# A change to a kernel

A Trainium2 kernel in raw Bass for eight cores. Each change is traced through the code before it is run; then its result is given, and at the end why.

## The inputs

From the reference program:

~~~python
kernel_name = 'mk_seq_postln_d1_jaxref_1024_541b17'
~~~

The reference program's inputs, by name, type and shape, before any split over the cores:

~~~text
L0_attn_x: float32 [8, 2048, 1024]
L0_attn_ln1_g: float32 [1024]
L0_attn_ln1_b: float32 [1024]
L0_attn_Wk: float32 [1024, 1024]
L0_attn_Wv: float32 [1024, 1024]
L0_attn_Wr: float32 [1024, 1024]
L0_attn_Wo: float32 [1024, 1024]
L0_attn_time_decay: float32 [1024]
L0_attn_time_first: float32 [1024]
L0_attn_mix_k: float32 [1024]
L0_attn_mix_v: float32 [1024]
L0_attn_mix_r: float32 [1024]
L0_attn_ln2_g: float32 [1024]
L0_attn_ln2_b: float32 [1024]
L0_attn_Wfk: float32 [1024, 4096]
L0_attn_Wfv: float32 [4096, 1024]
L0_attn_Wfr: float32 [1024, 1024]
L0_ffn_W_experts: float32 [8, 1024, 1024]
L0_ffn_b_experts: float32 [8, 1024]
L0_ffn_W_router: float32 [8, 1024]
L0_ffn_b_router: float32 [8]
~~~

## The kernel

This version passes the check below. Parts that the changes do not touch are left out, as marked.

~~~python
import numpy as np
import concourse.bass as bass
import concourse.mybir as mybir
from concourse.bass_utils import run_bass_kernel_spmd
F32 = mybir.dt.float32
BF16 = mybir.dt.bfloat16
I32 = mybir.dt.int32
U32 = mybir.dt.uint32
ALU = mybir.AluOpType
ACT = mybir.ActivationFunctionType
AX = mybir.AxisListType
D = 1024
NT = 8
L = 2048
C = 512
NC = L // C
NG = L // 128
F = 4096
E = 8
LNEPS = 1e-5
WKVEPS = 1e-8
ACT_SET_LN_EXP = 6
HT = 22
NTILE = 2 * HT
GA = 12
NA = 6
ROWW = 1552
XBO = 1024
XBW = ROWW - XBO
XGR = 6
XTR = 3
YOR = 5
NW = 5 * NC
def build_nc():
    nc = bass.Bass("TRN2", target_bir_lowering=False)
    def din(name, shape):
        return nc.dram_tensor(name, shape, F32, kind="ExternalInput").ap()
    def dint(name, shape, dt):
        return nc.dram_tensor(name, shape, dt, kind="Internal").ap()
    x_h = din("x", [L, D])
    Wk_h = din("Wk", [D, D])
    Wv_h = din("Wv", [D, D])
    Wr_h = din("Wr", [D, D])
    Wo_h = din("Wo", [D, D])
    Wfk_h = din("Wfk", [D, F])
    Wfv_h = din("Wfv", [F, D])
    Wfr_h = din("Wfr", [D, D])
    WexpT_h = din("WexpT", [E, D, D])
    cols_h = din("cols", [128, 9 * NT])
    wrt_h = din("wrt", [128, NT * E])
    bexp_h = din("b_experts", [E, D])
    brouter_h = din("b_router", [1, E])
    out_h = nc.dram_tensor("out", [L, D], F32, kind="ExternalOutput").ap()
    x2_hbm = dint("x2_hbm", [L, D], F32)
    z2_hbm = dint("z2_hbm", [L, D], BF16)
    row_hbm = dint("row_hbm", [L, ROWW], F32)
    xb_hbm = dint("xb_hbm", [L, XBW], F32)
    y_hbm = dint("y_hbm", [L, D], F32)
    wfk_b = dint("wfk_b", [D, F], BF16)
    wfv_b = dint("wfv_b", [F, D], BF16)
    wfr_b = dint("wfr_b", [D, D], BF16)
    wexp_b = dint("wexp_b", [E, D, D], BF16)
    MB = 17536
    CAP = 211808
    A0 = 12288
    cur = [0]
    def size_of(shape, dtype):
        return int(np.prod(shape[1:])) * (2 if dtype == BF16 else 4)
    def const_at(name, shape, dtype):
        off = cur[0]
        cur[0] = (off + size_of(shape, dtype) + 31) & ~31
        assert cur[0] <= A0, (name, cur[0])
        return nc.alloc_sbuf_tensor_at(name, shape, dtype, offset=MB + off)
    def at(name, shape, dtype, off):
        assert A0 + off + size_of(shape, dtype) <= CAP, (name, off)
        return nc.alloc_sbuf_tensor_at(name, shape, dtype, offset=MB + A0 + off)
# ... lines 77 to 84 left out
    ident_f = const_at("ident_f", [128, 128], F32)
    ident_b = const_at("ident_b", [128, 128], BF16)
    tri_b = const_at("tri_b", [128, 128], BF16)
    ones_b = const_at("ones_b", [128, 128], BF16)
# ... lines 89 to 92 left out
    carB = const_at("carB", [128, NT], F32)
    st = [const_at(f"st{i}", [128, 12], F32) for i in range(2)]
    mv = [const_at(f"mv{i}", [128, 2], F32) for i in range(2)]
    ngm = [const_at(f"ngm{i}", [128, 1], F32) for i in range(2)]
    rs = [const_at(f"rs{i}", [128, 2], F32) for i in range(2)]
    st2 = [const_at(f"stb{i}", [128, 12], F32) for i in range(2)]
    mv2 = [const_at(f"mvb{i}", [128, 2], F32) for i in range(2)]
# ... lines 100 to 148 left out
    tok_f = const_at("tok_f", [128, HT], F32)
    tok_u = [const_at(f"tok_u{r}", [128, HT], U32) for r in range(2)]
    g1, b1, g2, b2, mk, mvv, mr, td, tf = [cols[:, i * NT:(i + 1) * NT] for i in range(9)]
    Wk_sb = at("Wk_sb", [128, NT * D], BF16, 0)
# ... lines 153 to 160 left out
    XP = C + 2
# ... lines 162 to 169 left out
    xw = [at(f"xw{i}", [128, D], F32, 186400 + 4096 * i) for i in range(2)]
    z2 = [at(f"z2{i}", [128, D], BF16, 194592 + 2048 * i) for i in range(2)]
    Wfv_s = [at(f"Wfv_s{h}", [128, 32 * C], BF16, 32768 * h) for h in range(2)]
    wring = [at("wr0", [128, NT * D], BF16, 65536), at("wr1", [128, NT * D], BF16, 90112)]
    ym = at("ym", [128, NT * C], BF16, 81920)
    z2in = at("z2in", [128, 4 * D], BF16, 106496)
    yn = at("yn", [128, NT * XP], BF16, 114688)
    rr = [at(f"rr{i}", [128, D], BF16, 122912 + 2048 * i) for i in range(4)]
    kk = [at(f"kk{j}", [128, C], BF16, 131104 + 1024 * j) for j in range(32)]
    RB4 = 4 * ROWW
    x3 = [at(f"x3_{i}", [128, ROWW], F32, 163872 + RB4 * i) for i in range(4)]
    x3b = [t.bitcast(BF16)[:, 2 * XBO + 32:2 * ROWW] for t in x3]
    t1 = [at(f"t1_{i}", [128, C], F32, 188704 + 2048 * i) for i in range(2)]
    rrt = t1 + [at("rrt2", [128, C], F32, 192800)]
    xh = t1
    x3T = at("x3T", [128, D], F32, 194848)
    Wxp = [at(f"Wxp{k}", [128, E * D], BF16, 16384 * k) for k in range(NT)]
    KORD = [4, 5, 6, 0, 1, 2, 3, 7]
    XGO = [131104 + RB4 * i for i in range(4)] + [163872, 163872 + RB4]
    xr_ = [at(f"xrow{i}", [128, ROWW], F32, o) for i, o in enumerate(XGO)]
    xg = [t.bitcast(BF16)[:, 2 * XBO + 32:2 * ROWW] for t in xr_]
    xgT = [at(f"xgT{i}", [128, D], BF16, 131104 + 4 * RB4 + 2048 * i) for i in range(XTR)]
    yo = [at(f"yo{i}", [128, D], F32, o) for i, o in enumerate((188704, 192800, 176288, 180384, 184480))]
    bank = [nc.alloc_psum_tensor(f"bank{i}", [128, 512], F32) for i in range(8)]
    Tb = [bank[i].bitcast(BF16) for i in range(2)]
    Tf = [bank[0], bank[1]]
    KB, VB, RB, WB = bank[2], bank[3], bank[4], [bank[6], bank[7]]
    KKB, RRB, FB = [bank[2], bank[3]], [bank[4], bank[5]], [bank[6], bank[7]]
    YB = [[bank[2 + 2 * i], bank[3 + 2 * i]] for i in range(3)]
    def yb(t):
        return YB[2 * (t % 2)] if t < NA else YB[(1, 0, 2)[(t - NA) % 3]]
    def sem(name):
        return nc.alloc_semaphore(name)
    col_ld, wrt_ld, br_ld, bexp_ld = sem("col_ld"), sem("wrt_ld"), sem("br_ld"), sem("bexp_ld")
    const, cdve, ewc = sem("const"), sem("cdve"), sem("ewc")
    wk_ld = [sem(f"wk_ld{h}") for h in range(2)]
    wv_ld = [sem(f"wv_ld{h}") for h in range(2)]
    wr_ld = [sem(f"wr_ld{h}") for h in range(2)]
    wo_ld = sem("wo_ld")
    wfk_ca = [sem(f"wfk_ca{q}") for q in range(4)]
    wfv_ca = [sem(f"wfv_ca{q}") for q in range(4)]
# ... lines 211 to 221 left out
    wev, bn2, z2s = sem("wev"), sem("bn2"), sem("z2s")
    ring_ld = [sem(f"ring_ld{i}") for i in range(2)]
    wfv_ld = [sem(f"wfv_ld{q}") for q in range(4)]
    z2in_ld = sem("z2in_ld")
    s_ld = [sem(f"s_ld{i}") for i in range(4)]
    xh_ld = [sem(f"xh_ld{i}") for i in range(2)]
    ynz, yms, xas = sem("ynz"), sem("yms"), sem("xas")
    kkmm, relu, sq = sem("kkmm"), sem("relu"), sem("sq")
    rrmm, rre, rrs = sem("rrmm"), sem("rre"), sem("rrs")
    ffmm, ffe, x3a, bn3, x3n, x3c = sem("ffmm"), sem("ffe"), sem("x3a"), sem("bn3"), sem("x3n"), sem("x3c")
    row_st = [sem(f"row_st{i}") for i in range(4)]
    lgm, negs, exs = sem("lgm"), sem("negs"), sem("exs")
    rwds, rwtm, rwts, biasm, biase = (
        sem("rwds"), sem("rwtm"), sem("rwts"), sem("biasm"), sem("biase"))
    cums, ohqs, mtm, mts = sem("cums"), sem("ohqs"), sem("mtm"), sem("mts")
    cntm, sels, selm, idxs = sem("cntm"), sem("sels"), sem("selm"), sem("idxs")
    wx_ld = [sem(f"wx_ld{k}") for k in range(NT)]
    xg_ld = [sem(f"xg_ld{i}") for i in range(XGR)]
    yg_ld = [sem(f"yg_ld{i}") for i in range(XGR)]
    xtp, xte, pmm, yev, bn4, lno = sem("xtp"), sem("xte"), sem("pmm"), sem("yev"), sem("bn4"), sem("lno")
    y_st = [sem(f"y_st{i}") for i in range(YOR)]
    o_st = [sem(f"o_st{i}") for i in range(YOR)]
    def rows_of(h, g):
        return h[g * 128:(g + 1) * 128, :]
    def xtile(g):
        return xr[g - 2] if g in (2, 3) else xl[g % 2]
    def xtile_ld(g):
        return (xl_ld[g], 16) if g < 4 else (xl_ld[g % 2], 16 * (g // 2))
    def xnc(d, o, w):
        return xn[:, d * XP + o: d * XP + o + w]
    def ync(d, o, w):
        return yn[:, d * XP + o: d * XP + o + w]
    def blk(t, d):
        return t[:, d * C:(d + 1) * C]
    def wq(t, kt, o, w):
        return t[:, kt * D + o: kt * D + o + w]
    def halves(t, h):
        return t[:, h * C:(h + 1) * C]
    def u_ff(c, d):
        if c == 0:
            return 32 + d
        return 24 + 16 * c + (d if d < 6 else d + 2)
    def u_rt(g, h):
        c, i = g // 4, g % 4
        if c == NC - 1:
            return 40 + 16 * c + 2 * i + h
        return 40 + 16 * c + (6 if i == 0 else 8 + 2 * i) + h
    FFORD = [[(k // 2, k % 2) for k in range(8)]] * (NC - 1) + [
        [(0, 0), (0, 1), (1, 0), (1, 1), (2, 0), (3, 0), (2, 1), (3, 1)]]
    def ff_k(c, k):
        i, h = FFORD[c][k]
        return 4 * c + i, h
    def stages(c, idx):
        if c == NC - 1:
            return [(idx - o, 4 * c + i) for i, o in enumerate((2, 4, 7, 8)) if 0 <= idx - o <= 5]
        out = []
        for i in range(3, -1, -1):
            pos = idx - 2 * i - 2
            if 0 <= pos <= 6 and pos != 3:
                out.append((pos if pos < 3 else pos - 1, 4 * c + i))
        return out
    def lg_bank(g):
        return FB[0] if g < 12 and g % 4 > 1 else KKB[0]
    def mt_bank(g):
        if g == NG - 1:
            return RRB[1], 256
        return FB[1] if g < 12 and g % 4 else KKB[1], 0
    def attn_t(c, d):
        lo = 2 if c == 0 else 0
        if c + 1 < NC and lo <= d < lo + 4:
            return [(c + 1, 2 * (d - lo)), (c + 1, 2 * (d - lo) + 1)]
        return []
    def attn_mix(c, d):
        if c + 1 == NC:
            return []
        if c == 0:
            return [[], [], [0], [1, 2], [3, 4], [5], [6], [7]][d]
        return [[0], [1], [2], [3], [4], [5], [6, 7], []][d]
# ... lines 300 to 303 left out
    def sq_src(h, off, w, n):
        return bass.AP(h.tensor, off, [[w, 128], [128 * w, NT], [1, n]])
    def sq_dst(t, o, n):
        return bass.AP(t, o, [[NT * D, 128], [D, NT], [1, n]])
    def load_xl(e, g):
        if g > 5:
            e.wait_ge(zs, g - 1)
        elif g > 3:
            e.wait_ge(zs, g - 3)
        e.dma_start(xtile(g)[:], rows_of(x_h, g)).then_inc(xtile_ld(g)[0], 16)
    def load_xr(e, g):
        if g > 1:
            e.wait_ge(wev, 2 * (g - 1))
        else:
            e.wait_ge(zs, 3 + g)
        e.dma_start(xr[g % 2][:], rows_of(x_h, g)).then_inc(xr_ld[g % 2], 16)
    def store_x2(e, g):
        e.wait_ge(wev, 2 * (g + 1))
        e.dma_start(rows_of(x2_hbm, g), xw[g % 2][:]).then_inc(x2_st[g % 2], 16)
    def store_z2(e, g):
        e.wait_ge(z2s, g + 1)
        e.dma_start(rows_of(z2_hbm, g), z2[g % 2][:]).then_inc(z2_st[g % 2], 16)
    def load_wfv(e, q, h):
        e.dma_start(bass.AP(Wfv_s[h], q * 8 * C, [[32 * C, 128], [C, 8], [1, C]]),
                    bass.AP(wfv_b.tensor, q * 8 * 128 * D + h * C, [[D, 128], [128 * D, 8], [1, C]])
                    ).then_inc(wfv_ld[q], 16)
# ... lines 330 to 376 left out
    def load_ring(e, w):
# ... lines 378 to 387 left out
        else:
            e.wait_ge(wfr_ca, 16)
            src = sq_src(wfr_b, 0, D, D)
        e.dma_start(sq_dst(wring[w % 2], 0, D), src).then_inc(ring_ld[w % 2], 16)
    def load_s(e, g):
        if g > 3:
            e.wait_ge(row_st[g % 4], 32 * (g // 4))
        e.wait_ge(x2_st[g % 2], 16 * (g // 2 + 1))
        e.dma_start(x3[g % 4][:, 0:D], rows_of(x2_hbm, g)).then_inc(s_ld[g % 4], 16)
    def load_xh(e, g):
        if g % 4 == 0 and g:
            e.wait_ge(x3a, 2 * g)
        for h in range(2):
            n = 2 * g + h
            if n > 1:
                e.wait_ge(xas, n - 1)
            e.dma_start(xh[h][:], x_h[g * 128:(g + 1) * 128, h * C:(h + 1) * C]).then_inc(xh_ld[h], 16)
    def store_row(e, g):
        e.wait_ge(biase, 2 * (g + 1))
        e.dma_start(rows_of(row_hbm, g), x3[g % 4][:]).then_inc(row_st[g % 4], 16)
        e.dma_start(rows_of(xb_hbm, g), x3[g % 4][:, XBO:ROWW]).then_inc(row_st[g % 4], 16)
    def load_z2in(e, c):
        e.wait_ge(tp, u_ff(c - 1, 7) + 1)
        for i in range(2):
            e.wait_ge(z2_st[i], 16 * 2 * (c + 1))
        e.dma_start(bass.AP(z2in, 0, [[4 * D, 128], [D, 4], [1, D]]),
                    bass.AP(z2_hbm.tensor, c * C * D, [[D, 128], [128 * D, 4], [1, D]])).then_inc(z2in_ld, 16)
# ... lines 415 to 440 left out
                load_plane(e, 7, 0, E // 2)
            if c + 1 < NC:
                store_row(e, 4 * c)
    def load_plane(e, k, lo, hi):
        e.dma_start(bass.AP(Wxp[k], lo * D, [[E * D, 128], [D, hi - lo], [1, D]]),
                    bass.AP(wexp_b.tensor, lo * D * D + k * 128 * D, [[D, 128], [D * D, hi - lo], [1, D]])
                    ).then_inc(wx_ld[k], 16)
    def moe_sync(e):
        e.wait_ge(ffmm, 30)
        for k in range(2):
            load_plane(e, k, 0, E)
        e.wait_ge(ffmm, 32)
        for k in range(2, 4):
            load_plane(e, k, 0, E)
        e.wait_ge(ffe, 32)
        load_plane(e, 7, E // 2, E)
        for g in range(12, 16):
            store_row(e, g)
        for i in range(YOR):
            e.wait_ge(o_st[i], 16 * sum(1 for t in range(HT, NTILE) if t % YOR == i))
    def pe_attn_t(e, c, d):
        n = 8 * c + d
        if d == 0:
            e.wait_ge(zs, 4 * (c + 1))
        if n > 1:
            e.wait_ge(te, n - 1)
        for i in range(4):
            m = e.transpose(Tb[n % 2][:, i * 128:(i + 1) * 128], z[i][:, d * 128:(d + 1) * 128], ident_b[:])
        m.then_inc(tp, 1)
    def pe_ff_t(e, c, d):
        n = u_ff(c, d)
        if d == 0:
            e.wait_ge(z2in_ld, 16 * (c + 1))
        e.wait_ge(te, n - 1)
        for i in range(4):
            m = e.transpose(Tb[n % 2][:, i * 128:(i + 1) * 128], z2in[:, i * D + d * 128: i * D + d * 128 + 128],
                            ident_b[:])
        m.then_inc(tp, 1)
    def pe_group(e, out, lhs, rhs, n, s, ready=None):
        for kt in range(n):
            if ready is not None:
                e.wait_ge(ready, kt + 1)
            m = e.matmul(out, lhs(kt), rhs(kt), start=(kt == 0), stop=(kt == n - 1))
        m.then_inc(s, 1)
    def pe_wo(e, c, d):
        n = 8 * c + d
        i, h = d // 2, d % 2
        if d == 0:
            e.wait_ge(ws, 8 * (c + 1))
            if c == 0:
                e.wait_ge(wo_ld, 16)
        if n > 1:
            e.wait_ge(wev, n - 1)
        pe_group(e, WB[h][:], lambda kt: wr_[c % 2][:, kt * C + i * 128: kt * C + i * 128 + 128],
                 lambda kt: wq(Wo_sb, kt, h * C, C), NT, womm)
    def pe_attention(e):
        for d in range(NT):
            pe_attn_t(e, 0, d)
        for c in range(NC):
            par = c % 2
            for d in range(NT):
# ... lines 502 to 506 left out
                if n:
                    e.wait_ge(eks, n)
                pe_group(e, KB[:], lambda kt: wq(Wk_sb, kt, d * 128, 128), lambda kt: blk(xm_k[par], kt), NT, kmm,
                         mixk if n == 0 else None)
                if c == 0 and d % 4 == 0:
                    e.wait_ge(wv_ld[d // 4], 16)
# ... lines 513 to 588 left out
    def pe_ff(e):
        for c in range(NC):
# ... lines 591 to 621 left out
            for k in range(8):
                n = 8 * c + k
                i, h = k // 2, k % 2
                if n > 1:
                    e.wait_ge(rre, n - 1)
                pe_group(e, RRB[h][:], lambda kt: ync(kt, 1 + i * 128, 128), lambda kt: wq(wring[w % 2], kt, h * C, C),
                         NT, rrmm)
            for k in range(8):
# ... lines 630 to 643 left out
                for s, g in stages(c, k):
                    pe_stage(e, s, g)
                if c == NC - 1 and k == 0:
                    pe_select_a(e)
    def pe_select_a(e):
        e.wait_ge(sels, 1)
        e.wait_ge(mts, GA)
        e.wait_ge(rre, 32)
        e.matmul(RRB[1][:, 48:48 + NA], mtab[:, 0:128], sel_a[:], start=True, stop=True)
        e.matmul(RRB[1][0:1, 56:56 + NA], ecol[:], sel_a[:], start=True, stop=True).then_inc(selm, 1)
    def pe_select_b(e):
        e.wait_ge(sels, 2)
        e.wait_ge(mts, NG)
        e.matmul(RRB[1][:, 64:64 + HT - NA], mtab[:, 0:128], sel_0[:], start=True, stop=True)
        e.matmul(RRB[1][:, 88:88 + HT], mtab[:, 128:256], sel_1[:], start=True, stop=True)
        e.matmul(RRB[1][0:1, 256:256 + HT - NA], ecol[:], sel_0[:], start=True, stop=True)
        e.matmul(RRB[1][0:1, 288:288 + HT], ecol[:], sel_1[:], start=True, stop=True).then_inc(selm, 1)
    def pe_xt(e, t):
        e.wait_ge(xg_ld[t % XGR], 16 * (t // XGR + 1))
        if t > 1:
            e.wait_ge(xte, t - 1)
        for kt in range(NT):
            m = e.transpose(Tb[t % 2][:, kt * 128:(kt + 1) * 128], xg[t % XGR][:, kt * 128:(kt + 1) * 128], ident_b[:])
        m.then_inc(xtp, 1)
    def pe_tile(e, t):
        e.wait_ge(xte, t + 1)
        if t == 0:
            e.wait_ge(negs, NG)
            e.wait_ge(mts, NG - 1)
        elif t == 1:
            e.wait_ge(ffe, 32)
        elif t < NA:
            e.wait_ge(yev, 2 * (t - 1))
        elif t == NA:
            e.wait_ge(biase, 2 * NG)
            e.wait_ge(idxs, 2)
        else:
            e.wait_ge(yev, 2 * (t - 2))
        with e.register() as slot_reg:
            e.reg_load(slot_reg, eoff_i[0:1, t:t + 1])
            start = e.snap(slot_reg, donate=True, min_val=0, max_val=(E - 1) * D)
            kept = []
            for i, kt in enumerate(KORD):
                if t == 0:
                    e.wait_ge(wx_ld[kt], 32 if kt == 7 else 16)
                for h in range(2):
                    m = e.matmul(yb(t)[h][:], xgT[t % XTR][:, kt * 128:(kt + 1) * 128],
                                 Wxp[kt][:, bass.ds(start + h * C, C)], start=(i == 0), stop=(i == NT - 1))
                    addr = int(m.ins.ins[0].regref.split("_")[-1])
                    e.free_register(bass.RegisterHandle("PE_tmp_%d" % addr, mybir.EngineType.PE))
                    if i == 0:
                        kept += [addr - 2] if h == 0 else [addr - 4, addr - 2]
            m.then_inc(pmm, 1)
            for r in kept:
                e.free_register(bass.RegisterHandle("PE_tmp_%d" % r, mybir.EngineType.PE))
    def pe_moe(e):
        for idx in range(8, 14):
            for s, g in stages(NC - 1, idx):
                pe_stage(e, s, g)
            if idx == 9:
# ... lines 704 to 706 left out
                pe_xt(e, 1)
            elif idx == 10:
                pe_tile(e, 0)
            elif idx == 11:
                pe_tile(e, 1)
                pe_select_b(e)
                pe_xt(e, 2)
        for t in range(2, NTILE):
            if t + 1 < NTILE:
                pe_xt(e, t + 1)
            pe_tile(e, t)
    def pe_prog(e):
        e.wait_ge(cdve, 1)
        pe_attention(e)
        e.wait_ge(cdve, 3)
        e.wait_ge(const, NCONST)
        pe_ff(e)
        pe_moe(e)
    def act_ln_small(e, mvt, rst, ngt):
        e.activation(rst[:, 0:1], mvt[:, 1:2], ACT.Ln, bias=lneps[:, 0:1])
        e.drain()
        e.activation(rst[:, 0:1], rst[:, 0:1], ACT.Exp, scale=-0.5)
        e.drain()
        e.activation(rst[:, 1:2], ngt[:, 0:1], ACT.Identity, scale=rst[:, 0:1])
        e.drain()
    def act_z(e, g):
        e.wait_ge(bn1, g + 1)
        act_ln_small(e, mv[g % 2], rs[g % 2], ngm[g % 2])
        if g % 4 == 0 and g:
            e.wait_ge(tp, 8 * (g // 4))
        e.activation(z[g % 4][:], xtile(g)[:], ACT.Identity, scale=rs[g % 2][:, 0:1],
                     bias=rs[g % 2][:, 1:2]).then_inc(zs, 1)
    def act_evac(e, c, d):
        n = 8 * c + d
        e.wait_ge(tp, n + 1)
        if c:
            e.wait_ge(mix, 8 * (c - 1) + d + 1)
            e.copy(xnc(d, 0, 1), xnc(d, C, 1))
            e.drain()
        e.activation(xnc(d, 1, C), Tb[n % 2][:, 0:C], ACT.Identity, scale=g1[:, d:d + 1],
                     bias=b1[:, d:d + 1]).then_inc(te, 1)
    def act_ff_evac(e, c, d):
        n = u_ff(c, d)
# ... lines 750 to 758 left out
        e.activation(ync(d, 1, C), Tb[n % 2][:, 0:C], ACT.Identity, scale=g2[:, d:d + 1],
                     bias=b2[:, d:d + 1]).then_inc(te, 1)
    def act_z2(e, g):
        e.wait_ge(bn2, g + 1)
        act_ln_small(e, mv2[g % 2], rs2[g % 2], ngm2[g % 2])
        if g > 1:
            e.wait_ge(z2_st[g % 2], 16 * (g // 2))
        e.activation(z2[g % 2][:], xw[g % 2][:], ACT.Identity, scale=rs2[g % 2][:, 0:1],
                     bias=rs2[g % 2][:, 1:2]).then_inc(z2s, 1)
    def act_ek(e, n):
        e.wait_ge(kmm, n + 1)
        if n > 1:
            e.wait_ge(scb, n - 1)
        e.activation(ek[n % 2][:], KB[:], ACT.Exp).then_inc(eks, 1)
    def act_lnb(e, n):
        e.wait_ge(scb, n + 1)
        e.copy(carB[:, n % NT: n % NT + 1], Bs[n % 2][:, C - 1:C]).then_inc(carb, 1)
        e.drain()
        e.activation(Bs[n % 2][:], Bs[n % 2][:], ACT.Ln, bias=wkveps[:, 0:1]).then_inc(lnb, 1)
    def act_q(e, n):
        e.wait_ge(rmm, n + 1)
        if n > 1:
            e.wait_ge(ws, n - 1)
        e.activation(qs[n % 2][:], RB[:], ACT.Exp, scale=-1.0).then_inc(qes, 1)
        e.drain()
        e.activation(qs[n % 2][:], qs[n % 2][:], ACT.Ln, bias=1.0).then_inc(l1s, 1)
    def act_rc(e, n):
        e.wait_ge(lsum, n + 1)
        e.activation(qs[n % 2][:], qs[n % 2][:], ACT.Exp, scale=-1.0).then_inc(rcs, 1)
    def act_attention(e):
        for d in range(NT):
# ... lines 790 to 813 left out
    def act_stage(e, s, g):
        if s == 0:
            if g:
                e.wait_ge(lgm, g)
            for h in range(2):
                u = u_rt(g, h)
                e.wait_ge(tp, u + 1)
                e.copy(x3T[:, h * C:(h + 1) * C], Tf[u % 2][:]).then_inc(te, 1)
        elif s == 1:
            e.wait_ge(negs, g + 1)
            e.activation(ex8[:], mx8[:], ACT.Exp, bias=negm[:, 0:1]).then_inc(exs, 1)
    def act_ln3(e, g):
        e.wait_ge(bn3, g + 1)
        act_ln_small(e, mv2[g % 2], rs2[g % 2], ngm2[g % 2])
        e.activation(x3[g % 4][:, 0:D], x3[g % 4][:, 0:D], ACT.Identity, scale=rs2[g % 2][:, 0:1],
                     bias=rs2[g % 2][:, 1:2]).then_inc(x3n, 1)
    def act_ff(e):
        for c in range(NC):
            for j in range(32):
                n = 32 * c + j
                e.wait_ge(kkmm, n + 1)
                if j == 0 and c:
                    e.wait_ge(ffmm, 8 * c)
                e.activation(kk[j][:], KKB[n % 2][:], ACT.Relu, scale=0.5).then_inc(relu, 1)
                if c and j % 4 == 3:
                    for s, g in stages(c - 1, 8 + j // 4):
                        act_stage(e, s, g)
            for s in range(8 + 2):
                e.drain()
                if s < 8:
# ... lines 844 to 846 left out
                    e.wait_ge(rrmm, n + 1)
                    e.activation(rrt[s % 3][:], RRB[s % 2][:], ACT.Exp, scale=-1.0).then_inc(rre, 1)
                if 1 <= s < 9:
                    e.activation(rrt[(s - 1) % 3][:], rrt[(s - 1) % 3][:], ACT.Ln, bias=1.0)
                if s >= 2:
                    k = s - 2
                    e.activation(halves(rr[k // 2], k % 2), rrt[k % 3][:], ACT.Exp, scale=-1.0).then_inc(rrs, 1)
            for k in range(8):
                if k < 4 and c + 1 < NC:
# ... lines 856 to 864 left out
    def act_moe(e):
        def evac(t):
            e.wait_ge(xtp, t + 1)
            if t >= XTR:
                e.wait_ge(pmm, t - XTR + 1)
            e.copy(xgT[t % XTR][:], Tb[t % 2][:]).then_inc(xte, 1)
        evac(0)
        for t in range(NTILE):
            if t + 1 < NTILE:
                evac(t + 1)
            if t > HT + 1:
                act_fin(e, t - 2)
        for t in range(NTILE - 2, NTILE):
            act_fin(e, t)
    def act_fin(e, t):
        k = t - HT
        e.wait_ge(bn4, k + 1)
        act_ln_small(e, mv[k % 2], rs[k % 2], ngm[k % 2])
        e.activation(yo[t % YOR][:], yo[t % YOR][:], ACT.Identity, scale=rs[k % 2][:, 0:1],
                     bias=rs[k % 2][:, 1:2]).then_inc(lno, 1)
    def act_prog(e):
        e.add_instruction(mybir.InstLoadActFuncSet(
            name=e.bass.get_next_instruction_name(), act_func_set_id=ACT_SET_LN_EXP, ins=[], outs=[]))
        e.wait_ge(const, 3)
        for g in range(4):
            act_z(e, g)
        e.wait_ge(const, NCONST)
        e.wait_ge(col_ld, 16)
        e.activation(tdtmp[:], td, ACT.Exp)
        e.drain()
        e.activation(ew_c[:], tdtmp[:], ACT.Exp, scale=-1.0).then_inc(ewc, 1)
        e.activation(etf_c[:], tf, ACT.Exp).then_inc(ewc, 1)
        act_attention(e)
        act_ff(e)
        act_moe(e)
    def dve_stats(e, src, stt, mvt, ngt, s):
        e.bn_stats(stt[:, 0:6], src[:, 0:C])
        e.bn_stats(stt[:, 6:12], src[:, C:D])
        e.drain()
        e.bn_aggr(mvt[:], stt[:])
        e.drain()
        e.tensor_scalar(ngt[:], mvt[:, 0:1], -1.0, None, ALU.mult).then_inc(s, 1)
    def dve_ln1(e, g):
        s, v = xtile_ld(g)
        e.wait_ge(s, v)
        if g > 1:
            e.wait_ge(zs, g - 1)
        dve_stats(e, xtile(g), st[g % 2], mv[g % 2], ngm[g % 2], bn1)
    def mix_one(e, dst, m, c, d, s):
        e.scalar_tensor_tensor(blk(dst[c % 2], d), blk(xm_r[c % 2], d), m[:, d:d + 1], xnc(d, 0, C),
                               ALU.mult, ALU.add).then_inc(s, 1)
    def dve_dx(e, c, d):
        e.wait_ge(te, 8 * c + d + 1)
        if c > 1 and d == 0:
            e.wait_ge(rmm, 8 * (c - 1))
        e.tensor_tensor(blk(xm_r[c % 2], d), xnc(d, 1, C), xnc(d, 0, C), ALU.subtract)
        e.drain()
    def dve_mix(e, c, d):
        dve_dx(e, c, d)
        mix_one(e, xm_k, mk, c, d, mixk)
        mix_one(e, xm_v, mvv, c, d, mixv)
        mix_one(e, xm_r, mr, c, d, mix)
    def dve_scan(e, n):
# ... lines 928 to 940 left out
        else:
            ia, ib = carA[:, d:d + 1], carB[:, d:d + 1]
            e.wait_ge(carb, 8 * (c - 1) + d + 1)
        e.tensor_tensor_scan(Bs[n % 2][:], ew_b, ek[n % 2][:], ib, ALU.mult, ALU.add).then_inc(scb, 1)
        e.tensor_tensor_scan(As[n % 2][:], ew_b, pp[n % 2][:], ia, ALU.mult, ALU.add)
    def dve_lsum(e, n):
        e.wait_ge(lnb, n + 1)
        e.wait_ge(l1s, n + 1)
        e.tensor_tensor(qs[n % 2][:], qs[n % 2][:], Bs[n % 2][:], ALU.add).then_inc(lsum, 1)
    def dve_w(e, n):
        c, d = n // NT, n % NT
        e.wait_ge(rcs, n + 1)
        if c > 1 and d == 0:
            e.wait_ge(womm, 8 * (c - 1))
        e.tensor_copy(carA[:, d:d + 1], As[n % 2][:, C - 1:C])
        e.tensor_tensor(blk(wr_[c % 2], d), As[n % 2][:], qs[n % 2][:], ALU.mult).then_inc(ws, 1)
    def dve_resid(e, c, d):
# ... lines 958 to 960 left out
        if h == 0:
            e.wait_ge(xr_ld[g % 2], 16 * (g // 2 + 1))
            if g > 1:
                e.wait_ge(z2s, g - 1)
                e.wait_ge(x2_st[g % 2], 16 * (g // 2))
        e.tensor_tensor(halves(xw[g % 2], h), WB[h][:], halves(xr[g % 2], h), ALU.add).then_inc(wev, 1)
        e.drain()
        e.bn_stats(st2[g % 2][:, 6 * h:6 * h + 6], halves(xw[g % 2], h))
        if h == 1:
            e.drain()
            e.bn_aggr(mv2[g % 2][:], st2[g % 2][:])
            e.drain()
            e.tensor_scalar(ngm2[g % 2][:], mv2[g % 2][:, 0:1], -1.0, None, ALU.mult).then_inc(bn2, 1)
    def dve_ym(e, c, d):
        n = u_ff(c, d)
        e.wait_ge(te, n + 1)
        if c and d == 0:
            e.wait_ge(kkmm, 32 * c)
        e.tensor_tensor(blk(ym, d), ync(d, 1, C), ync(d, 0, C), ALU.add).then_inc(yms, 1)
    def dve_attention(e):
        for d in range(NT):
# ... lines 982 to 1006 left out
    def dve_stage(e, s, g):
        if s == 1:
# ... lines 1009 to 1016 left out
            e.drain()
            e.tensor_scalar(negm[:], mx8[:, 0:1], -1.0, None, ALU.mult).then_inc(negs, 1)
            e.max_index(ix8[:], mx8[:], lg[:])
            e.drain()
# ... lines 1021 to 1038 left out
            e.drain()
            e.scalar_tensor_tensor(rwd[:], o12[:, 0:8], pw[:, 0:1], rwd[:], ALU.mult, ALU.add).then_inc(rwds, 1)
        elif s == 2:
            oht = oh[g % 2]
# ... lines 1043 to 1046 left out
            e.tensor_copy(rwT_b[g % 3][:], RRB[1][0:8, 128:256]).then_inc(rwts, 1)
            e.tensor_tensor(cum[:], cum[:], oht[:], ALU.add).then_inc(cums, 1)
            e.drain()
            e.tensor_reduce(rank[:], bass.AP(t16, 0, [[16, 128], [8, 2], [1, 8]]), AX.X, ALU.add)
# ... lines 1051 to 1073 left out
        elif s == 3:
# ... lines 1075 to 1079 left out
            bk, o = mt_bank(g)
            e.tensor_tensor(mtab[:], bk[:, o:o + 256], mtab[:], ALU.add).then_inc(mts, 1)
        elif s > 3:
            h = s - 4
            e.wait_ge(biasm, 2 * g + h + 1)
            e.wait_ge(x3c, g + 1)
            e.tensor_tensor(halves(x3[g % 4], h), RRB[0][:, 0:C], halves(x3[g % 4], h), ALU.add).then_inc(biase, 1)
    def by_expert(t, o, n):
        return bass.AP(t, o, [[t.shape[1], 128], [8, n], [1, 8]])
    def eq_by(n):
        return bass.AP(eqm, 0, [[8, 128], [0, n], [1, 8]])
    def dve_index_a(e):
# ... lines 1092 to 1115 left out
        e.drain()
        e.tensor_scalar(sel_a[:], iota_f[:, 0:NA], pos2[:, 0:1], None, ALU.is_equal).then_inc(sels, 1)
    def dve_index_b(e):
        e.drain()
# ... lines 1120 to 1146 left out
        e.tensor_scalar(sel_0[:], iota_f[:, 0:HT - NA], pos2[:, 0:1], None, ALU.is_equal)
        e.tensor_scalar(sel_1[:], iota_f[:, 0:HT], pos2[:, 1:2], None, ALU.is_equal).then_inc(sels, 1)
    def dve_tok(e, r, lo, hi, o):
        e.tensor_scalar(tok_f[:, 0:hi - lo], RRB[1][:, o:o + hi - lo], -1.0, 4096.0, ALU.mult, ALU.add)
        e.drain()
        return e.tensor_copy(tok_u[r][:, lo:hi], tok_f[:, 0:hi - lo])
    def dve_lists_a(e):
        e.wait_ge(selm, 1)
        e.tensor_copy(eoff_i[0:1, 0:NA], RRB[1][0:1, 56:56 + NA])
        dve_tok(e, 0, 0, NA, 48).then_inc(idxs, 1)
    def dve_lists_b(e):
        e.wait_ge(selm, 2)
        e.tensor_copy(eoff_i[0:1, NA:HT], RRB[1][0:1, 256:256 + HT - NA])
        e.tensor_copy(eoff_i[0:1, HT:2 * HT], RRB[1][0:1, 288:288 + HT])
        dve_tok(e, 0, NA, HT, 64)
        e.drain()
        dve_tok(e, 1, 0, HT, 88).then_inc(idxs, 1)
    def dve_ff(e):
        for c in range(NC):
# ... lines 1166 to 1171 left out
            for k in range(8):
# ... lines 1173 to 1177 left out
                if n > 1:
                    e.wait_ge(x3a, n - 1)
                e.tensor_tensor(t1[n % 2][:], FB[n % 2][:], halves(rr[g % 4], h), ALU.mult).then_inc(ffe, 1)
                e.wait_ge(x3a, n + 1)
                e.bn_stats(st2[g % 2][:, 6 * h:6 * h + 6], halves(x3[g % 4], h))
                if h == 1:
                    if g > 1:
                        e.wait_ge(x3n, g - 1)
                    e.drain()
                    e.bn_aggr(mv2[g % 2][:], st2[g % 2][:])
                    e.drain()
                    e.tensor_scalar(ngm2[g % 2][:], mv2[g % 2][:, 0:1], -1.0, None, ALU.mult).then_inc(bn3, 1)
                if c + 1 < NC and k < 4:
                    for d in range(2 * k, 2 * k + 2):
                        dve_ym(e, c + 1, d)
                for s, g in stages(c, k):
                    dve_stage(e, s, g)
                if c == NC - 1 and k == 0:
                    dve_lists_a(e)
    def dve_out(e, t):
        r, k = (0, t) if t < HT else (1, t - HT)
        for h in range(2):
            if h == 0:
                e.wait_ge(pmm, t + 1)
                if t >= HT:
                    e.wait_ge(yg_ld[t % XGR], 16 * sum(1 for q in range(HT, t + 1) if q % XGR == t % XGR))
                if t == 2:
                    e.wait_ge(row_st[2], 32 * 4)
                elif t == 3:
                    e.wait_ge(row_st[3], 32 * 4)
                if t >= YOR:
                    p = t - YOR
                    if p < HT:
                        e.wait_ge(y_st[t % YOR], 16 * (p // YOR + 1))
                    else:
                        e.wait_ge(o_st[t % YOR], 16 * sum(1 for q in range(HT, p + 1) if q % YOR == t % YOR))
            e.scalar_tensor_tensor(halves(yo[t % YOR], h), yb(t)[h][:], xr_[t % XGR][:, D + r:D + r + 1],
                                   halves(xr_[t % XGR], h), ALU.mult, ALU.add).then_inc(yev, 1)
        if r:
            if k > 1:
                e.wait_ge(lno, k - 1)
            e.drain()
            dve_stats(e, yo[t % YOR], st[k % 2], mv[k % 2], ngm[k % 2], bn4)
    def dve_moe(e):
        for idx in range(8, 14):
            for s, g in stages(NC - 1, idx):
                dve_stage(e, s, g)
            if idx == 11:
                dve_out(e, 0)
                dve_lists_b(e)
        for t in range(1, NTILE):
            dve_out(e, t)
    def dve_prog(e):
        e.wait_ge(const, 2)
        e.tensor_scalar(ident_b[:], iota_f[:], iota_p[:, 0:1], None, ALU.is_equal).then_inc(cdve, 1)
        for g in range(4):
            dve_ln1(e, g)
        e.tensor_scalar(ident_f[:], iota_f[:], iota_p[:, 0:1], None, ALU.is_equal).then_inc(cdve, 1)
        e.tensor_scalar(tri_b[:], iota_f[:], iota_p[:, 0:1], None, ALU.is_gt).then_inc(cdve, 1)
        e.wait_ge(const, NCONST)
        e.wait_ge(col_ld, 16)
        e.tensor_copy(ppart[:], iota_p[:])
        e.tensor_scalar(negp[:], iota_p[:], -1.0, None, ALU.mult)
        e.drain()
        e.tensor_single_scalar(eq_i[:], ppart[:], 4, ALU.arith_shift_right)
        e.drain()
        e.tensor_copy(eq_f[:], eq_i[:])
        e.drain()
        e.scalar_tensor_tensor(jq[:], eq_f[:], -16.0, iota_p[:], ALU.mult, ALU.add)
        e.tensor_scalar(eqm[:], iota_f[:, 0:8], eq_f[:, 0:1], None, ALU.is_equal)
        e.tensor_scalar(ecol[:], eq_f[:], float(D), None, ALU.mult)
        dve_attention(e)
        dve_ff(e)
        dve_moe(e)
    NCONST = 10
    def cast_load(e, dst, src, s):
        e.dma_start(dst, src).then_inc(s, 16)
    def pool_casts(e, k):
        if k < 4:
            cast_load(e, bass.AP(wfk_b.tensor, k * D, [[F, D], [1, D]]), bass.AP(Wfk_h.tensor, k * D, [[F, D], [1, D]]),
                      wfk_ca[k])
        elif k == 4:
            cast_load(e, wfr_b, Wfr_h, wfr_ca)
        elif k < 9:
            q = k - 5
            cast_load(e, wfv_b[q * D:(q + 1) * D, :], Wfv_h[q * D:(q + 1) * D, :], wfv_ca[q])
        else:
            ex = k - 9
            cast_load(e, wexp_b[ex], WexpT_h[ex], exp_ca)
    def pool_attention(e):
# ... lines 1268 to 1278 left out
        for i in range(4):
            e.memset(x3[i][:, D:XBO + 16], 0.0)
    def pool_xadd(e, g):
        e.wait_ge(s_ld[g % 4], 16 * (g // 4 + 1))
        for h in range(2):
            e.wait_ge(xh_ld[h], 16 * (g + 1))
            e.tensor_tensor(halves(x3[g % 4], h), xh[h][:], halves(x3[g % 4], h), ALU.add).then_inc(xas, 1)
    def pool_ff(e):
        for c in range(NC):
# ... lines 1288 to 1293 left out
            for k in range(8):
                n = 8 * c + k
                g, h = ff_k(c, k)
                e.wait_ge(ffe, n + 1)
                e.tensor_tensor(halves(x3[g % 4], h), t1[n % 2][:], halves(x3[g % 4], h), ALU.add).then_inc(x3a, 1)
                if n == 31:
                    pool_first(e)
                if h == 1:
                    e.wait_ge(x3n, g + 1)
                    e.tensor_copy(x3b[g % 4], x3[g % 4][:, 0:D]).then_inc(x3c, 1)
    def gather_row(e, t, last):
        e.indirect_dma_start(xr_[t % XGR][:], None, row_hbm[0:last, :],
                             bass.IndirectOffsetOnAxis(tok_u[0][:, t:t + 1], 0),
                             bounds_check=last - 1, oob_is_err=False).then_inc(xg_ld[t % XGR], 16)
    def pool_first(e):
        e.wait_ge(idxs, 1)
        for i in range(4):
            e.wait_ge(row_st[i], 32 * (GA // 4))
        e.wait_ge(ffmm, 32)
        for t in range(2):
            gather_row(e, t, GA * 128)
    def pool_moe(e):
        last_row = e.to_reg(L - 1)
        def gather_x(t):
            e.indirect_dma_start(xr_[t % XGR][:, XBO:ROWW], None, xb_hbm,
                                 bass.IndirectOffsetOnAxis(tok_u[1][:, t - HT:t - HT + 1], 0),
                                 bounds_check=last_row, oob_is_err=False).then_inc(xg_ld[t % XGR], 16)
        def gather_y(t):
            e.indirect_dma_start(xr_[t % XGR][:, 0:D], None, y_hbm,
                                 bass.IndirectOffsetOnAxis(tok_u[1][:, t - HT:t - HT + 1], 0),
                                 bounds_check=last_row, oob_is_err=False).then_inc(yg_ld[t % XGR], 16)
        def scatter(h, s, t):
            r, k = (0, t) if t < HT else (1, t - HT)
            e.indirect_dma_start(h, bass.IndirectOffsetOnAxis(tok_u[r][:, k:k + 1], 0), yo[t % YOR][:], None,
                                 bounds_check=last_row, oob_is_err=False).then_inc(s[t % YOR], 16)
        for t in range(2, NA):
            if t > 3:
                e.wait_ge(row_st[t - 4], 32 * 4)
            gather_row(e, t, GA * 128)
        e.wait_ge(idxs, 2)
        for t in range(HT):
            e.wait_ge(yev, 2 * (t + 1))
            scatter(y_hbm, y_st, t)
            if t == 0:
                for i in range(4):
                    e.wait_ge(row_st[i], 32 * 4)
            if t + XGR < HT:
                gather_row(e, t + XGR, L)
            else:
                gather_x(t + XGR)
        for i in range(YOR):
            e.wait_ge(y_st[i], 16 * sum(1 for q in range(HT) if q % YOR == i))
        for t in range(HT, HT + XGR):
            gather_y(t)
        for t in range(HT, NTILE):
            if t + XGR < NTILE:
                e.wait_ge(yev, 2 * (t + 1))
                gather_x(t + XGR)
                gather_y(t + XGR)
            if t > HT:
                e.wait_ge(lno, t - HT)
                scatter(out_h, o_st, t - 1)
        e.wait_ge(lno, HT)
        scatter(out_h, o_st, NTILE - 1)
    def pool_prog(e):
        e.iota(iota_f[:], [[1, 128]], channel_multiplier=0, allow_small_or_imprecise_dtypes=True).then_inc(const, 1)
        e.iota(iota_p[:], [[1, 1]], channel_multiplier=1, allow_small_or_imprecise_dtypes=True).then_inc(const, 1)
        e.memset(lneps[:], LNEPS).then_inc(const, 1)
        for h in range(2):
            for dst, src, s in [(Wk_sb, Wk_h, wk_ld), (Wv_sb, Wv_h, wv_ld), (Wr_sb, Wr_h, wr_ld)]:
                cast_load(e, sq_dst(dst, h * C, C), sq_src(src, h * C, D, C), s[h])
        cast_load(e, sq_dst(Wo_sb, 0, D), sq_src(Wo_h, 0, D, D), wo_ld)
        cast_load(e, bexp_sb[:], bexp_h, bexp_ld)
        e.memset(wkveps[:], WKVEPS).then_inc(const, 1)
        e.memset(ones_b[:], 1.0).then_inc(const, 1)
        e.memset(ones8[:], 1.0).then_inc(const, 1)
        e.memset(cum[:], 0.0).then_inc(const, 1)
        e.memset(bass.AP(xn, 0, [[NT * XP, 128], [XP, NT], [1, 1]]), 0.0).then_inc(const, 1)
        e.memset(mtab[:], 0.0).then_inc(const, 1)
        e.memset(a16[:], 0.0).then_inc(const, 1)
        pool_attention(e)
        pool_ff(e)
        pool_moe(e)
    with nc.Block() as blkk:
        @blkk.sync
        def _(eng):
            sync_prog(eng)
        @blkk.gpsimd
        def _(eng):
            pool_prog(eng)
        @blkk.tensor
        def _(eng):
            pe_prog(eng)
        @blkk.vector
        def _(eng):
            dve_prog(eng)
        @blkk.scalar
        def _(eng):
            act_prog(eng)
# ... lines 1393 to 1396 left out
    def col(name):
        return np.asarray(inputs[name]).reshape(NT, 128).T
# ... lines 1399 to 1426 left out
~~~

## The check

Each version is built for the chip and then run in the instruction-level simulator with its race detector on. The run must end, and the outputs must be finite and agree with the reference within bounds. A version can fail by a data race, a semaphore race, a deadlock, NaN or inf, wrong values, a read of memory that it has not written, or a refusal by the build. The simulator fills memory that was never written with NaN and refuses most reads of bytes that still belong to an earlier tile.

## Change 1, to the kernel above

~~~diff
--- before.py
+++ after.py
@@ -27,9 +27,9 @@
 ROWW = 1552
 XBO = 1024
 XBW = ROWW - XBO
-XGR = 6
+XGR = 8
 XTR = 3
-YOR = 5
+XBR = 4
 NW = 5 * NC
 def build_nc():
     nc = bass.Bass("TRN2", target_bir_lowering=False)
@@ -55,7 +55,7 @@
     z2_hbm = dint("z2_hbm", [L, D], BF16)
     row_hbm = dint("row_hbm", [L, ROWW], F32)
     xb_hbm = dint("xb_hbm", [L, XBW], F32)
-    y_hbm = dint("y_hbm", [L, D], F32)
+    y_hbm = dint("y_hbm", [L, ROWW], F32)
     wfk_b = dint("wfk_b", [D, F], BF16)
     wfv_b = dint("wfv_b", [F, D], BF16)
     wfr_b = dint("wfr_b", [D, D], BF16)
@@ -185,11 +185,12 @@
     x3T = at("x3T", [128, D], F32, 194848)
     Wxp = [at(f"Wxp{k}", [128, E * D], BF16, 16384 * k) for k in range(NT)]
     KORD = [4, 5, 6, 0, 1, 2, 3, 7]
-    XGO = [131104 + RB4 * i for i in range(4)] + [163872, 163872 + RB4]
+    XGO = [131104 + RB4 * i for i in range(4)] + [163872 + RB4 * i for i in range(4)]
     xr_ = [at(f"xrow{i}", [128, ROWW], F32, o) for i, o in enumerate(XGO)]
     xg = [t.bitcast(BF16)[:, 2 * XBO + 32:2 * ROWW] for t in xr_]
     xgT = [at(f"xgT{i}", [128, D], BF16, 131104 + 4 * RB4 + 2048 * i) for i in range(XTR)]
-    yo = [at(f"yo{i}", [128, D], F32, o) for i, o in enumerate((188704, 192800, 176288, 180384, 184480))]
+    xbuf = [at(f"xbuf{i}", [128, XBW], F32, 188704 + 4 * XBW * i) for i in range(XBR)]
+    xbg = [t.bitcast(BF16)[:, 32:2 * XBW] for t in xbuf]
     bank = [nc.alloc_psum_tensor(f"bank{i}", [128, 512], F32) for i in range(8)]
     Tb = [bank[i].bitcast(BF16) for i in range(2)]
     Tf = [bank[0], bank[1]]
@@ -237,10 +238,10 @@
     cntm, sels, selm, idxs = sem("cntm"), sem("sels"), sem("selm"), sem("idxs")
     wx_ld = [sem(f"wx_ld{k}") for k in range(NT)]
     xg_ld = [sem(f"xg_ld{i}") for i in range(XGR)]
-    yg_ld = [sem(f"yg_ld{i}") for i in range(XGR)]
+    xb_ld = [sem(f"xb_ld{i}") for i in range(XBR)]
     xtp, xte, pmm, yev, bn4, lno = sem("xtp"), sem("xte"), sem("pmm"), sem("yev"), sem("bn4"), sem("lno")
-    y_st = [sem(f"y_st{i}") for i in range(YOR)]
-    o_st = [sem(f"o_st{i}") for i in range(YOR)]
+    y_st = [sem(f"y_st{i}") for i in range(XGR)]
+    o_st = [sem(f"o_st{i}") for i in range(XGR)]
     def rows_of(h, g):
         return h[g * 128:(g + 1) * 128, :]
     def xtile(g):
@@ -456,8 +457,8 @@
         load_plane(e, 7, E // 2, E)
         for g in range(12, 16):
             store_row(e, g)
-        for i in range(YOR):
-            e.wait_ge(o_st[i], 16 * sum(1 for t in range(HT, NTILE) if t % YOR == i))
+        for i in range(XGR):
+            e.wait_ge(o_st[i], 16 * sum(1 for t in range(HT, NTILE) if t % XGR == i))
     def pe_attn_t(e, c, d):
         n = 8 * c + d
         if d == 0:
@@ -659,11 +660,16 @@
         e.matmul(RRB[1][0:1, 256:256 + HT - NA], ecol[:], sel_0[:], start=True, stop=True)
         e.matmul(RRB[1][0:1, 288:288 + HT], ecol[:], sel_1[:], start=True, stop=True).then_inc(selm, 1)
     def pe_xt(e, t):
-        e.wait_ge(xg_ld[t % XGR], 16 * (t // XGR + 1))
+        if HT <= t < HT + XBR:
+            e.wait_ge(xb_ld[t - HT], 16)
+            src = xbg[t - HT]
+        else:
+            e.wait_ge(xg_ld[t % XGR], 16 * (t // XGR + 1))
+            src = xg[t % XGR]
         if t > 1:
             e.wait_ge(xte, t - 1)
         for kt in range(NT):
-            m = e.transpose(Tb[t % 2][:, kt * 128:(kt + 1) * 128], xg[t % XGR][:, kt * 128:(kt + 1) * 128], ident_b[:])
+            m = e.transpose(Tb[t % 2][:, kt * 128:(kt + 1) * 128], src[:, kt * 128:(kt + 1) * 128], ident_b[:])
         m.then_inc(xtp, 1)
     def pe_tile(e, t):
         e.wait_ge(xte, t + 1)
@@ -880,8 +886,8 @@
         k = t - HT
         e.wait_ge(bn4, k + 1)
         act_ln_small(e, mv[k % 2], rs[k % 2], ngm[k % 2])
-        e.activation(yo[t % YOR][:], yo[t % YOR][:], ACT.Identity, scale=rs[k % 2][:, 0:1],
-                     bias=rs[k % 2][:, 1:2]).then_inc(lno, 1)
+        row = xr_[t % XGR][:, 0:D]
+        e.activation(row, row, ACT.Identity, scale=rs[k % 2][:, 0:1], bias=rs[k % 2][:, 1:2]).then_inc(lno, 1)
     def act_prog(e):
         e.add_instruction(mybir.InstLoadActFuncSet(
             name=e.bass.get_next_instruction_name(), act_func_set_id=ACT_SET_LN_EXP, ins=[], outs=[]))
@@ -1199,25 +1205,15 @@
         for h in range(2):
             if h == 0:
                 e.wait_ge(pmm, t + 1)
-                if t >= HT:
-                    e.wait_ge(yg_ld[t % XGR], 16 * sum(1 for q in range(HT, t + 1) if q % XGR == t % XGR))
-                if t == 2:
-                    e.wait_ge(row_st[2], 32 * 4)
-                elif t == 3:
-                    e.wait_ge(row_st[3], 32 * 4)
-                if t >= YOR:
-                    p = t - YOR
-                    if p < HT:
-                        e.wait_ge(y_st[t % YOR], 16 * (p // YOR + 1))
-                    else:
-                        e.wait_ge(o_st[t % YOR], 16 * sum(1 for q in range(HT, p + 1) if q % YOR == t % YOR))
-            e.scalar_tensor_tensor(halves(yo[t % YOR], h), yb(t)[h][:], xr_[t % XGR][:, D + r:D + r + 1],
-                                   halves(xr_[t % XGR], h), ALU.mult, ALU.add).then_inc(yev, 1)
+                e.wait_ge(xg_ld[t % XGR], 16 * (t // XGR + 1))
+            row = halves(xr_[t % XGR], h)
+            e.scalar_tensor_tensor(row, yb(t)[h][:], xr_[t % XGR][:, D + r:D + r + 1], row,
+                                   ALU.mult, ALU.add).then_inc(yev, 1)
         if r:
             if k > 1:
                 e.wait_ge(lno, k - 1)
             e.drain()
-            dve_stats(e, yo[t % YOR], st[k % 2], mv[k % 2], ngm[k % 2], bn4)
+            dve_stats(e, xr_[t % XGR], st[k % 2], mv[k % 2], ngm[k % 2], bn4)
     def dve_moe(e):
         for idx in range(8, 14):
             for s, g in stages(NC - 1, idx):
@@ -1315,17 +1311,18 @@
     def pool_moe(e):
         last_row = e.to_reg(L - 1)
         def gather_x(t):
-            e.indirect_dma_start(xr_[t % XGR][:, XBO:ROWW], None, xb_hbm,
+            e.indirect_dma_start(xbuf[t - HT][:], None, xb_hbm,
+                                 bass.IndirectOffsetOnAxis(tok_u[1][:, t - HT:t - HT + 1], 0),
+                                 bounds_check=last_row, oob_is_err=False).then_inc(xb_ld[t - HT], 16)
+        def gather_y(t):
+            e.indirect_dma_start(xr_[t % XGR][:], None, y_hbm,
                                  bass.IndirectOffsetOnAxis(tok_u[1][:, t - HT:t - HT + 1], 0),
                                  bounds_check=last_row, oob_is_err=False).then_inc(xg_ld[t % XGR], 16)
-        def gather_y(t):
-            e.indirect_dma_start(xr_[t % XGR][:, 0:D], None, y_hbm,
-                                 bass.IndirectOffsetOnAxis(tok_u[1][:, t - HT:t - HT + 1], 0),
-                                 bounds_check=last_row, oob_is_err=False).then_inc(yg_ld[t % XGR], 16)
-        def scatter(h, s, t):
-            r, k = (0, t) if t < HT else (1, t - HT)
-            e.indirect_dma_start(h, bass.IndirectOffsetOnAxis(tok_u[r][:, k:k + 1], 0), yo[t % YOR][:], None,
-                                 bounds_check=last_row, oob_is_err=False).then_inc(s[t % YOR], 16)
+        def stored(t):
+            if t < HT:
+                e.wait_ge(y_st[t % XGR], 16 * (t // XGR + 1))
+            else:
+                e.wait_ge(o_st[t % XGR], 16 * sum(1 for q in range(HT, t + 1) if q % XGR == t % XGR))
         for t in range(2, NA):
             if t > 3:
                 e.wait_ge(row_st[t - 4], 32 * 4)
@@ -1333,28 +1330,30 @@
         e.wait_ge(idxs, 2)
         for t in range(HT):
             e.wait_ge(yev, 2 * (t + 1))
-            scatter(y_hbm, y_st, t)
+            e.indirect_dma_start(y_hbm, bass.IndirectOffsetOnAxis(tok_u[0][:, t:t + 1], 0), xr_[t % XGR][:], None,
+                                 bounds_check=last_row, oob_is_err=False).then_inc(y_st[t % XGR], 16)
             if t == 0:
                 for i in range(4):
                     e.wait_ge(row_st[i], 32 * 4)
-            if t + XGR < HT:
-                gather_row(e, t + XGR, L)
-            else:
-                gather_x(t + XGR)
-        for i in range(YOR):
-            e.wait_ge(y_st[i], 16 * sum(1 for q in range(HT) if q % YOR == i))
-        for t in range(HT, HT + XGR):
+            if t + 6 < HT:
+                if t > 1:
+                    stored(t - 2)
+                gather_row(e, t + 6, L)
+            elif t + 6 < HT + XBR:
+                gather_x(t + 6)
+        for i in range(XGR):
+            e.wait_ge(y_st[i], 16 * sum(1 for q in range(HT) if q % XGR == i))
+        for t in range(HT, HT + 5):
             gather_y(t)
-        for t in range(HT, NTILE):
-            if t + XGR < NTILE:
-                e.wait_ge(yev, 2 * (t + 1))
-                gather_x(t + XGR)
-                gather_y(t + XGR)
+        for t in range(HT, NTILE + 1):
             if t > HT:
                 e.wait_ge(lno, t - HT)
-                scatter(out_h, o_st, t - 1)
-        e.wait_ge(lno, HT)
-        scatter(out_h, o_st, NTILE - 1)
+                e.indirect_dma_start(out_h, bass.IndirectOffsetOnAxis(tok_u[1][:, t - 1 - HT:t - HT], 0),
+                                     xr_[(t - 1) % XGR][:, 0:D], None,
+                                     bounds_check=last_row, oob_is_err=False).then_inc(o_st[(t - 1) % XGR], 16)
+            if t + 5 < NTILE:
+                stored(t - 3)
+                gather_y(t + 5)
     def pool_prog(e):
         e.iota(iota_f[:], [[1, 128]], channel_multiplier=0, allow_small_or_imprecise_dtypes=True).then_inc(const, 1)
         e.iota(iota_p[:], [[1, 1]], channel_multiplier=1, allow_small_or_imprecise_dtypes=True).then_inc(const, 1)
~~~

### Trace

1. The diff in order.
 - Constants: XGR 6→8, YOR removed, XBR=4.
 - `y_hbm` widens from D to ROWW=1552 columns.
 - `XGO` gains two slots, `yo` disappears, and `xbuf`/`xbg` appear.
 - Semaphores: `yg_ld` becomes `xb_ld` (4), and `y_st`/`o_st` have 8 each.
 - `moe_sync` has its final waits by XGR.
 - `pe_xt` reads `xbg` for tiles 22 to 25.
 - `act_fin` normalises in `xr_`.
 - `dve_out` works in place on `xr_`, waits on `xg_ld`, and drops the `yg_ld`, `row_st`, `y_st` and `o_st` waits.
 - `pool_moe` has new gathers, scatters and `stored`.

2. Space. RB4=6208. Slots 0 to 3 are 131104..155936, and `xgT` is 155936..162080. Slots 4 to 7 are 163872..188704, exactly `x3[0..3]`. `xbuf` is 188704 + 2112·i, ending at 197152, over `t1`, `rrt2` (192800..194848) and part of `x3T` (to 198944). With A0, 12288+197152=209440, below CAP 211808. There is no overlap among live buffers, so space closes.

3. First gathers over `x3`. Tiles 4 and 5 wait `row_st[0]` and `row_st[1]` at 128, that is four groups of two stores of 16. Tile 6 lands in slot 6 = `x3[2]` and tile 7 in `x3[3]`. At t=0 Pool waits all four `row_st` at 128 before `gather_row(e, t + 6, L)`. The removed `row_st` waits in `dve_out` protected `yo` over `x3`, which no longer exists.

4. Reuse in round one. At t=2, `stored(0)` waits `y_st[0]`≥16, then tile 8 goes into slot 0. At t=9, `stored(7)` waits `y_st[7]`≥16 before tile 15 enters slot 7. At t=15, `stored(13)` waits `y_st[5]`≥32 before tile 21 enters slot 5. PE's read of the slot precedes `pmm`, then `yev`, then the scatter. Each scatter is issued after `yev` 2(t+1), so it reads finished rows. One scatter per slot is outstanding, as the Trainium skill's DMA page advises for semaphores (one per in-flight slot).

5. Counts of `xg_ld`. Every tile 0..43 gives its slot one increment: tile 22 is the third on slot 6 (6, 14, 22) and 16·(22//8+1)=48. Tile 43 on slot 3 (3, 11, 19, 27, 35, 43) needs 96. Both agree.

6. Round two. All `y_st` are awaited first (slot 6: tiles 6 and 14 give 32; slot 0: 0, 8, 16 give 48). Then tiles 22..26 use slots 6, 7, 0, 1, 2. At t=22, `stored(19)` waits `y_st[3]`≥48, and tile 27 enters slot 3. At t=25 the scatter of tile 24 is issued and `stored(22)` waits `o_st[6]`≥16, whose scatter was issued at t=23; tile 30 follows. At t=38 `stored(35)` precedes tile 43, and 35 was scattered at t=36. At t=44 `lno`≥22 and the column is [21:22]. No cycle appears: of the gathers, PE's transposes of tiles 22 to 25 need only `xb_ld`, issued at t=16..19, and DVE then needs `gather_y`, which waits for completed scatters.

7. Does `y_hbm` hold what round two reads? The scatter writes the entire `xr_` row: y in 0:D, gates from D, bf16 x from 2·XBO+32. DVE alters only 0:D, so gate D+1 and x survive. Tiles 26 and later transpose x from this row; 22 to 25 take it from `xb_hbm`, whose stores were awaited at t=0. Each token's having a round-one place lies in left-out lines of `dve_index_a`/`dve_index_b`, which the diff leaves alone.

8. In-place arithmetic. DVE drains before `dve_stats` on `xr_`; ACT waits `bn4`; Pool waits `lno`. The scalar column D+r is outside the output half. DVE's added `xg_ld` wait replaces `yg_ld`. These are ordered.

9. Ordering of the write into `xbuf`. Pool waits `yev`≥34 for `gather_x(22)`. PE's reads of `x3T` precede its `pmm`, and the `t1` readers precede `x3a`, which DVE waits on. No unordered access follows.

10. What does `xbuf` hold where nothing lands? `dve_tok` computes 4096 minus the selected value, so an unfilled place carries an index above `last_row`, and `oob_is_err=False` leaves its row untouched. HT·128=2816 places serve 2048 tokens, so 768 are padding. One of tiles 22 to 25 has padding unless the leading experts fill 128-row tiles exactly; the data is not printed.

11. Which values are those? Formerly `gather_x` wrote a slice of an `xr_` slot, whose earlier bytes at that place were bf16 x (or bf16 `kk`), finite when read as bf16. Now padding rows of `xbuf[0]`/`xbuf[1]` keep fp32 `t1` products, `xbuf[2]` mostly fp32 `rrt2`, and `xbuf[3]` fp32 `x3T`. `xbg` bitcasts these to bf16. Each low half is a mantissa tail; about one in 256 has all eight exponent bits set, reading as NaN or inf. A padding row has 512 such halves, so about two each.

12. Where do they go? `pe_xt` transposes them into `Tb`, and ACT copies that into `xgT`. The Trainium skill describes a PE transpose as a matmul in transpose mode, `out = in.T @ identity`; evaluated as a product, one NaN at row k, feature p spoils feature p for all 128 tokens of that tile. If bits move unchanged, only the padding columns carry it, and then the bad row enters the matmul, PSUM and `xr_`, while its scatter is dropped as out of bounds. The skill does not say how NaN travels in that mode. In either case non-finite values appear on the way.

13. Weighing. Slots, semaphores, orders and counts all close; the riskiest ordering, in-place reuse of `xr_`, is closed by `stored(t - 2)` and `stored(t - 3)`. The remaining fault is reinterpreted fp32 leftovers in the padding rows of `xbuf`, harmless only if transpose keeps rows apart and intermediates are not judged. The forecast is narrowly a non-finite failure.

Verdict before the run: it produces NaN or inf (chance of passing: 44 in 100).

### Result

The version produced NaN or inf.

~~~text
NonfiniteError: bank0 has 69 nan elements, 0.052642822265625%
~~~

## Trying a fix

Steps 10 to 12 found this fault. 69 of 131072 elements is bank0's bf16 view `Tb[0]`, so an even tile, 22 or 24; 69 is no multiple of 128. Padding rows of `xbuf` need finite values, written and awaited before each `gather_x`.

~~~diff
--- before.py
+++ after.py
@@ -240,4 +240,5 @@
     xg_ld = [sem(f"xg_ld{i}") for i in range(XGR)]
     xb_ld = [sem(f"xb_ld{i}") for i in range(XBR)]
+    xbz = sem("xbz")
     xtp, xte, pmm, yev, bn4, lno = sem("xtp"), sem("xte"), sem("pmm"), sem("yev"), sem("bn4"), sem("lno")
     y_st = [sem(f"y_st{i}") for i in range(XGR)]
@@ -1312,4 +1313,6 @@
         last_row = e.to_reg(L - 1)
         def gather_x(t):
+            e.memset(xbuf[t - HT][:], 0.0).then_inc(xbz, 1)
+            e.wait_ge(xbz, t - HT + 1)
             e.indirect_dma_start(xbuf[t - HT][:], None, xb_hbm,
                                  bass.IndirectOffsetOnAxis(tok_u[1][:, t - HT:t - HT + 1], 0),
~~~

Each `xbuf` is zeroed at t=16 to 19, after `yev` 34 or more, when the uses of `t1`, `rrt2` and `x3T` are over. The `xbz` wait orders the memset before the gather, and `xb_ld` carries both to PE. Slots over `x3` and `kk` already hold finite bf16. One semaphore is added and no space. The risk left is a race or stale value that the NaN hid, judged small. Chance of passing: 88 in 100.

The patched version passed the check.

The run confirms that finite bytes in the `xbuf` padding rows are enough and that nothing else fails the check; the patched version was not run on a chip. The patch cures the fault. The `xbz` wait is needed, since memset and gather write the same bytes, but Pool now holds its queue for each memset at t=16 to 19. That the readers of `rrt2` and `x3T` are done by then rests partly on left-out lines.

## Why change 1 failed

The rule, from the code: `tok_f` is 4096 minus the selected value, so an unfilled place gets 4096, above `last_row` = 2047. With `oob_is_err=False` the gather leaves that row of its destination as it was.

Before the change `gather_x` wrote the x part of an `xr_` slot, whose leftovers were bf16 values.

Harm on a chip is unclear. If the transpose moves bits, only padding rows turn bad and their scatters are dropped. If it computes `in.T @ identity` as a product, real tokens are spoiled.

The trace in hindsight. The forecast was right. Steps 10 and 11 decided it. One clause is too narrow: step 10 lets tiles 22 to 25 escape padding only if the leading experts fill 128-row tiles exactly, but if tiles go expert by expert, a first expert with 512 or more tokens would fill all four as well.

The result settles two doubts. Padding did reach an early round-two tile. On step 12's alternative, 69 is below 127, the least number of NaN elements that one spread NaN or inf would leave in a feature's 128 tokens, so in the simulator the rows were kept apart. At about two per padding row, 69 suggests roughly 35 such rows, an estimate only.

Step 7 named a token's place in round one as resting on left-out lines of `dve_index_a` and `dve_index_b`. Step 10 left the expert counts open, since they depend on data not printed. The patched version passed, so in this check neither hid a second fault.

To carry over. When a gather that skips out-of-bounds rows is moved to a new buffer, find what the skipped rows last held and in which dtype, and whether those bytes stay finite in the dtype now read.
